# A change to a kernel

A Trainium2 kernel in raw Bass. Each change is traced through the code before it is run; then its result is given, and at the end why.

## The inputs

The reference program's inputs, by name, type and shape:

~~~text
x: float32 [50000, 160]
src: int32 [50000]
dst: int32 [50000]
edge_attr_32: float32 [50000, 32]
node_vec1: float32 [50000, 1]
L0_gnn_W1: float32 [64, 8, 64]
L0_gnn_W2: float32 [32, 8, 64]
L0_gnn_W3: float32 [64, 8, 32]
L0_gnn_W4: float32 [32, 8, 32]
L0_gnn_Wm: float32 [160, 160]
L0_gnn_bm: float32 [160]
L0_gnn_Wu: float32 [320, 160]
L0_gnn_bu: float32 [160]
~~~

## The kernel

This version passes the check below.

~~~python
import itertools
from contextlib import ExitStack
import concourse.bass as bass
from concourse import mybir
F32 = mybir.dt.float32
BF16 = mybir.dt.bfloat16
I32 = mybir.dt.int32
U32 = mybir.dt.uint32
U16 = mybir.dt.uint16
ALU = mybir.AluOpType
ACT = mybir.ActivationFunctionType
P = 128
TILES = 4
M1 = 4
NODES_A = 8
GN = P * NODES_A
AHEAD = 16
AGG_BUFS = 3
Y_BUFS = 5
GE = P * TILES
D = 160
NS, NV, DE = 64, 32, 32
ET = 10
NPROD = 22
USES = 6
ROUNDS = 7
XW = 224
MW = D + 1
SET_ROWS = 8
EPS = 1e-5
PACKED = {"ident": P, "eye4": NV, "sum": NV, "trash": TILES, "dup": 2, "w1": 4 * NS, "w2": 2 * NS, "w3": P,
          "w4": 2 * NV, "wux_a": D, "wux_b": D}
def shift(group, by, m=M1):
    j, u = group
    return j + (u + by) // m, (u + by) % m
def number(group, m=M1):
    return group[0] * m + group[1]
def at_least(group, least, m=M1):
    return not isinstance(group[0], int) or number(group, m) >= least
def run_slots(engine, slot, first, last, loop_from, loop_to, m=M1):
    assert loop_from % m == 0 and loop_to % m == 0
    for s in range(first, loop_from):
        slot((s // m, s % m))
    with engine.Fori(loop_from // m, loop_to // m) as j:
        for u in range(m):
            slot((j, u))
    for s in range(loop_to, last):
        slot((s // m, s % m))
def build(nc, x, x_rows, x_t, dst_idx, src_idx, src_row, e_rep, packed, packed_first, bu, out):
    n_nodes = x.shape[0]
    n_groups = dst_idx.shape[0]
    n_rows = (n_nodes + 2 * P + 1 + P - 1) // P * P
    full = n_nodes // GN
    rest = (n_nodes - full * GN) // NODES_A
    n_out = full + (rest > 0)
    assert rest * NODES_A + full * GN == n_nodes and n_out > AHEAD
    agg = nc.dram_tensor("agg", [n_rows, D], F32, kind="Internal").ap()
    with ExitStack() as ctx:
        def sb(name, shape, dt=F32):
            return ctx.enter_context(nc.sbuf_tensor(name, shape, dt))
        def two(name, shape, dt=F32):
            return [sb(f"{name}{u}", shape, dt) for u in range(2)]
        def four(name, shape, dt=F32):
            return [sb(f"{name}{u}", shape, dt) for u in range(M1)]
        def sem(name):
            return ctx.enter_context(nc.semaphore(name))
        packed_sb = sb("packed_sb", [P, sum(PACKED.values())])
        at = dict(zip(PACKED, itertools.accumulate([0, *PACKED.values()])))
        part = lambda name: packed_sb[:, at[name]:at[name] + PACKED[name]]
        ident_sb, eye4_sb, sum_sb = part("ident"), part("eye4"), part("sum")
        trash_sb, dup_sb = part("trash"), part("dup")
        w1_sb = part("w1").rearrange("p (t c) -> p t c", t=4)
        w2_sb = part("w2").rearrange("p (t c) -> p t c", t=2)
        w3_sb = part("w3")
        w4_sb = part("w4").rearrange("p (t c) -> p t c", t=2)
        wux_a, wux_b = part("wux_a"), part("wux_b")
        taken_bf = sb("taken_bf", [P, 1], BF16)
        wc_s = sb("wc_s", [P, D])
        wc_v = sb("wc_v", [97, D])
        start_rows = sb("start_rows", [P, SET_ROWS * D])
        dst_sb = four("dst_sb", [P, TILES], I32)
        src_sb = four("src_sb", [P, TILES], I32)
        row_sb = four("row_sb", [P, GE], U16)
        e_sb = two("e_sb", [P, ET, GE])
        xg = two("xg", [P, TILES, XW])
        spread = sb("spread", [P, TILES, 3 * P])
        A_sb = two("A_sb", [P, GE])
        prod = two("prod", [P, NPROD, GE])
        S_sb = two("S_sb", [P, GE])
        V_sb = two("V_sb", [97, GE])
        neg_src = two("neg_src", [P, TILES])
        apart = sb("apart", [P, TILES, 2 * P])
        same = two("same", [P, TILES, 2 * P])
        met = two("met", [P, 2, P], BF16)
        msg = two("msg", [P, TILES, MW])
        summed = four("summed", [P, 2, 2 * MW])
        moved = sb("moved", [P, TILES])
        row_idx = four("row_idx", [P, TILES], I32)
        stage = prod[0][:, :, :].rearrange("p n e -> p (n e)")
        wm_a, wm_b = stage[:, 0:225], stage[0:32, 225:450]
        wu2_a, wu2_b = stage[:, 450:610], stage[0:32, 610:770]
        nodes = prod[0][:, :, :].rearrange("p n e -> p (n e)")
        NB = GN * D // P
        an = [nodes[:, b * NB:(b + 1) * NB] for b in range(AGG_BUFS)]
        yn = [nodes[:, (AGG_BUFS + b) * NB:(AGG_BUFS + b + 1) * NB] for b in range(Y_BUFS)]
        homes = [e_sb[0][:, :, :], e_sb[1][:, :, :], prod[1][:, :, :]]
        xT = [home.rearrange("p n e -> p (n e)")[:, b * NB:(b + 1) * NB]
              for home, count in zip(homes, (4, 4, 8)) for b in range(count)]
        assert len(xT) == AHEAD
        stats = two("stats", [P, NODES_A, 6])
        mv = two("mv", [P, NODES_A, 2])
        eps_sb = sb("eps_sb", [P, 1])
        std = two("std", [P, NODES_A])
        rstd = two("rstd", [P, NODES_A])
        shift_n = two("shift_n", [P, NODES_A])
        ps = ctx.enter_context(nc.psum_tensor("ps", [P, 8, 512], F32))
        M_BANK, S_BANK, V_BANK, T_BANK = 0, 2, 3, 4
        msg_ps = ps[:, M_BANK:M_BANK + 2, 0:2 * MW]
        def t_bank(g, k):
            return T_BANK + (g[1] * USES + k) % 4
        consts_in = sem("consts_in")
        start_rows_in = sem("start_rows_in")
        start_rows_set = sem("start_rows_set")
        table_set = [sem(f"table_set{u}") for u in range(6)]
        dst_in = [sem(f"dst_in{u}") for u in range(M1)]
        src_in = [sem(f"src_in{u}") for u in range(M1)]
        es_in = [sem(f"es_in{u}") for u in range(M1)]
        ev_in = [sem(f"ev_in{u}") for u in range(M1)]
        x_gathered = [sem(f"x_gathered{u}") for u in range(M1)]
        scattered_a = sem("scattered_a")
        scattered_b = sem("scattered_b")
        xT_in = [sem(f"xT_in{b}") for b in range(AHEAD)]
        agg_in = [sem(f"agg_in{b}") for b in range(AGG_BUFS)]
        nodes_out = [sem(f"nodes_out{b}") for b in range(Y_BUFS)]
        pool_passed = sem("pool_passed")
        sp_passed = sem("sp_passed")
        wc_ready = sem("wc_ready")
        t_ready = sem("t_ready")
        rounds = sem("rounds")
        msg_ready = sem("msg_ready")
        summed_ready = sem("summed_ready")
        upd_ready = sem("upd_ready")
        scaled = sem("scaled")
        x_spread = sem("x_spread")
        A_copied = sem("A_copied")
        S_copied = sem("S_copied")
        V_copied = sem("V_copied")
        negated = sem("negated")
        apart_done = sem("apart_done")
        same_done = sem("same_done")
        msg_copied = sem("msg_copied")
        summed_copied = sem("summed_copied")
        std_done = sem("std_done")
        normed = sem("normed")
        setup_done = sem("setup_done")
        wc_copied = sem("wc_copied")
        multiplied = sem("multiplied")
        parts_added = sem("parts_added")
        idx_step = sem("idx_step")
        added = sem("added")
        stats_done = sem("stats_done")
        mv_done = sem("mv_done")
        dve_passed = sem("dve_passed")
        rstd_step = sem("rstd_step")
        CONSTS = 2
        PIECES = (n_rows // P + SET_ROWS - 1) // SET_ROWS
        PIECES_OUT = 6
        DVE_SETUP = 9
        def hold(engine, passed):
            engine.sem_inc(passed, 1)
        block = ctx.enter_context(nc.Block())
        @block.sync
        def _(sp):
            def load_es(g):
                if at_least(g, 2):
                    sp.wait_ge(multiplied, number(g) * USES - 2 * USES + 4)
                    hold(sp, sp_passed)
                if at_least(g, 10):
                    sp.wait_ge(scattered_a, number(g) * 32 - 5 * 32 + 32)
                    hold(sp, sp_passed)
                sp.dma_start(e_sb[g[1] % 2][:, 0:4, :], e_rep[number(g), :, 0:4, :].unsqueeze(0).to_broadcast([32, 4, 4, GE])
                             ).then_inc(es_in[g[1]], 16)
            def load_ev(g):
                if at_least(g, 2):
                    sp.wait_ge(multiplied, number(g) * USES - 2 * USES + 6)
                    hold(sp, sp_passed)
                if at_least(g, 9):
                    sp.wait_ge(scattered_a, number(g) * 32 - 4 * 32 + 16)
                    hold(sp, sp_passed)
                sp.dma_start(e_sb[g[1] % 2][:, 4:ET, :], e_rep[number(g), :, 4:ET, :].unsqueeze(0).to_broadcast([32, 4, ET - 4, GE])
                             ).then_inc(ev_in[g[1]], 16)
            def load_dst(g):
                if at_least(g, 4):
                    sp.wait_ge(x_gathered[g[1]], g[0] * 64)
                sp.dma_start(dst_sb[g[1]][:, :], dst_idx[number(g), :, :]).then_inc(dst_in[g[1]], 16)
            def load_src(g):
                if at_least(g, 4):
                    sp.wait_ge(idx_step, number(g) * 2 - 6)
                    hold(sp, sp_passed)
                    sp.wait_ge(apart_done, number(g) - 3)
                sp.dma_start(src_sb[g[1]][:, :], src_idx[number(g), :, :]).then_inc(src_in[g[1]], 16)
                sp.dma_start(row_sb[g[1]][:, :], src_row[number(g), :, :].to_broadcast([P, GE])).then_inc(src_in[g[1]], 16)
            def start_table(k):
                if k >= PIECES_OUT:
                    sp.wait_ge(table_set[k % PIECES_OUT], 16 * (k // PIECES_OUT))
                cols = slice(k * SET_ROWS * D, min((k + 1) * SET_ROWS, n_rows // P) * D)
                sp.dma_start(agg.rearrange("(p r) d -> p (r d)", p=P)[:, cols],
                             start_rows[:, 0:cols.stop - cols.start]).then_inc(table_set[k % PIECES_OUT], 16)
            def slot(s):
                live = lambda d: not isinstance(s[0], int) or 0 <= number(s) + d < n_groups
                if live(4):
                    load_dst(shift(s, 4))
                if live(1):
                    load_src(shift(s, 1))
                if live(1) and at_least(s, 1):
                    load_ev(shift(s, 1))
                if live(2):
                    load_es(shift(s, 2))
                if isinstance(s[0], int) and number(s) < 4:
                    for k in range(PIECES * (number(s) + 4) // 8, PIECES * (number(s) + 5) // 8):
                        start_table(k)
            sp.dma_start(start_rows[:, 0:D], bu.to_broadcast([P, D])).then_inc(start_rows_in, 16)
            for b in range(4):
                load_dst((0, b))
            load_es((0, 0))
            load_ev((0, 0))
            load_src((0, 0))
            sp.wait_ge(start_rows_set, 1)
            for k in range(PIECES // 8):
                start_table(k)
            load_es((0, 1))
            load_ev((0, 1))
            for k in range(PIECES // 8, PIECES // 2):
                start_table(k)
            run_slots(sp, slot, 0, n_groups, 8, (n_groups - 4) // M1 * M1)
            def load_xT(n):
                if n >= AHEAD:
                    sp.wait_ge(upd_ready, n - AHEAD + 1)
                sp.dma_start(xT[n % AHEAD], x_t[n, :, :]).then_inc(xT_in[n % AHEAD], 16)
            def load_agg(n):
                if n >= AGG_BUFS:
                    sp.wait_ge(added, n - AGG_BUFS + 1)
                parts = rest if n == full else P
                sp.dma_start(an[n % AGG_BUFS][0:parts, :],
                             agg[n * GN:n * GN + parts * NODES_A, :].rearrange("(p s) d -> p (s d)", s=NODES_A)
                             ).then_inc(agg_in[n % AGG_BUFS], 16)
            for n in range(AHEAD):
                if n == 0:
                    sp.wait_ge(multiplied, USES * (n_groups - 1))
                if n == 4:
                    sp.wait_ge(multiplied, USES * n_groups)
                if n == 8:
                    sp.wait_ge(rounds, ROUNDS * n_groups)
                if n in (0, 2, 4, 6, 8, 10, 13):
                    sp.wait_ge(scattered_a, 16 * (2 * n_groups - 6 + min(n // 2, 6)))
                load_xT(n)
            sp.wait_ge(scattered_a, 32 * n_groups)
            sp.wait_ge(scattered_b, 32 * n_groups)
            def ahead(n):
                return min(AHEAD + (n_out - AHEAD) * n // (n_out - 4), n_out)
            for n in range(n_out):
                load_agg(n)
                for m in range(ahead(max(n - 1, 0)), ahead(n)):
                    load_xT(m)
        @block.gpsimd
        def _(pool):
            def gather(g, q):
                if q == 0:
                    pool.wait_ge(dst_in[g[1]], g[0] * 16 + 16)
                    if at_least(g, 2):
                        pool.wait_ge(t_ready, number(g) * USES - 2 * USES + 1)
                        pool.wait_ge(x_spread, number(g) - 1)
                    hold(pool, pool_passed)
                nc.gpsimd.indirect_dma_start(
                    xg[g[1] % 2][:, q, :], None, x_rows,
                    bass.IndirectOffsetOnAxis(dst_sb[g[1]][:, q:q + 1].bitcast(U32), 0)
                ).then_inc(x_gathered[g[1]], 16)
            def scatter(g, q):
                if q == 0:
                    pool.wait_ge(summed_copied, number(g) + 1)
                    pool.wait_ge(idx_step, number(g) * 2 + 2)
                if q % 2 == 0:
                    if at_least(g, 1) or q:
                        pool.wait_ge(scattered_a, number(g) * 32 + q * 8)
                        pool.wait_ge(scattered_b, number(g) * 32 + q * 8)
                    else:
                        for u in range(PIECES_OUT):
                            pool.wait_ge(table_set[u], 16 * ((PIECES - u + PIECES_OUT - 1) // PIECES_OUT))
                    hold(pool, pool_passed)
                nc.gpsimd.indirect_dma_start(
                    agg, bass.IndirectOffsetOnAxis(row_idx[g[1]][:, q:q + 1].bitcast(U32), 0),
                    summed[g[1]][:, q // 2, q % 2 * MW:q % 2 * MW + D], None, compute_op=ALU.add
                ).then_inc(scattered_b if q % 2 else scattered_a, 16)
            def slot(s):
                live = lambda d: not isinstance(s[0], int) or 0 <= number(s) + d < n_groups
                for pair in range(2):
                    if live(2):
                        gather(shift(s, 2), 2 * pair)
                        gather(shift(s, 2), 2 * pair + 1)
                    if live(-3):
                        scatter(shift(s, -3), 2 * pair)
                        scatter(shift(s, -3), 2 * pair + 1)
            run_slots(pool, slot, -2, n_groups + 3, 8, (n_groups - 2) // M1 * M1)
            for n in range(n_out):
                parts = rest if n == full else P
                pool.wait_ge(normed, n + 1)
                hold(pool, pool_passed)
                pool.dma_start(out[n * GN:n * GN + parts * NODES_A, :].rearrange("(p s) d -> p (s d)", s=NODES_A),
                               yn[n % Y_BUFS][0:parts, :]).then_inc(nodes_out[n % Y_BUFS], 16)
            for b in range(Y_BUFS):
                pool.wait_ge(nodes_out[b], 16 * ((n_out - b + Y_BUFS - 1) // Y_BUFS))
        @block.scalar
        def _(act):
            act.dma_start(stage[:, 0:770], packed_first).then_inc(consts_in, 16)
            act.dma_start(packed_sb[:, :], packed).then_inc(consts_in, 16)
            act.wait_ge(consts_in, 16 * CONSTS)
            half = 0.5 ** 0.5
            nc.scalar.mul(w1_sb[:, :, :], w1_sb[:, :, :], half / (64 * 8) ** 0.5).then_inc(scaled, 1)
            nc.scalar.mul(w2_sb[:, :, :], w2_sb[:, :, :], half / (3 * 32 * 8) ** 0.5).then_inc(scaled, 1)
            nc.scalar.mul(w3_sb[:, :], w3_sb[:, :], half / (64 * 8) ** 0.5).then_inc(scaled, 1)
            nc.scalar.mul(w4_sb[:, :, :], w4_sb[:, :, :], half / (32 * 8) ** 0.5).then_inc(scaled, 1)
            def spread_x(g):
                act.wait_ge(x_gathered[g[1]], g[0] * 64 + 64)
                if at_least(g, 1):
                    act.wait_ge(t_ready, number(g) * USES - USES + 4)
                nc.scalar.activation(spread[:, :, :].rearrange("p q (c r) -> p q c r", r=4),
                                     xg[g[1] % 2][:, :, P:XW].unsqueeze(3).to_broadcast([P, TILES, 3 * NV, 4]),
                                     ACT.Copy).then_inc(x_spread, 1)
            def copy_A(g):
                act.wait_ge(t_ready, number(g) * USES + 1)
                nc.scalar.activation(A_sb[g[1] % 2][:, :], ps[:, t_bank(g, 0), :], ACT.Copy).then_inc(A_copied, 1)
            def copy_S(g):
                act.wait_ge(rounds, number(g) * ROUNDS + ROUNDS)
                if at_least(g, 2):
                    act.wait_ge(msg_ready, number(g) - 1)
                nc.scalar.activation(S_sb[g[1] % 2][:, :], ps[:, S_BANK, :], ACT.Copy).then_inc(S_copied, 1)
            def copy_V(g):
                act.wait_ge(rounds, number(g) * ROUNDS + ROUNDS)
                nc.scalar.activation(V_sb[g[1] % 2][0:96, :], ps[0:96, V_BANK, :], ACT.Copy).then_inc(V_copied, 1)
            def negate(g):
                act.wait_ge(src_in[g[1]], g[0] * 32 + 32)
                if at_least(g, 2):
                    act.wait_ge(apart_done, number(g) - 1)
                nc.scalar.activation(neg_src[g[1] % 2][:, :], src_sb[g[1]][:, :], ACT.Copy, scale=-1.0).then_inc(negated, 1)
            def find_apart(g):
                act.wait_ge(negated, number(g) + 1)
                if at_least(g, 1):
                    act.wait_ge(same_done, number(g) * 2)
                for q in range(TILES):
                    pair = row_sb[g[1]][:, q // 2 * 2 * P:q // 2 * 2 * P + 2 * P]
                    last = nc.scalar.activation(apart[:, q, :], pair, ACT.Abs, bias=neg_src[g[1] % 2][:, q:q + 1])
                last.then_inc(apart_done, 1)
            def find_same(g):
                act.wait_ge(apart_done, number(g) + 1)
                if at_least(g, 2):
                    act.wait_ge(summed_ready, number(g) - 1)
                nc.scalar.activation(same[g[1] % 2][:, :, :], apart[:, :, :], ACT.Relu, bias=1.0,
                                     scale=-1.0).then_inc(same_done, 1)
                nc.scalar.activation(met[g[1] % 2][:, :, :], apart[:, 0:TILES:2, P:2 * P], ACT.Relu, bias=1.0,
                                     scale=-1.0).then_inc(same_done, 1)
            def copy_msg(g):
                act.wait_ge(msg_ready, number(g) + 1)
                if at_least(g, 2):
                    act.wait_ge(summed_ready, number(g) - 1)
                nc.scalar.activation(msg[g[1] % 2][:, :, 0:D].rearrange("p (a b) d -> p a b d", a=2),
                                     msg_ps.rearrange("p a (b d) -> p a b d", b=2)[:, :, :, 0:D],
                                     ACT.Copy).then_inc(msg_copied, 1)
            def copy_summed(g):
                act.wait_ge(summed_ready, number(g) + 1)
                if at_least(g, 4):
                    act.wait_ge(scattered_a, number(g) * 32 - 96)
                    act.wait_ge(scattered_b, number(g) * 32 - 96)
                nc.scalar.activation(summed[g[1]][:, :, :], msg_ps, ACT.Copy).then_inc(summed_copied, 1)
            def slot(s):
                live = lambda d: not isinstance(s[0], int) or 0 <= number(s) + d < n_groups
                if live(-2):
                    copy_S(shift(s, -2))
                    copy_V(shift(s, -2))
                    find_apart(shift(s, -2))
                if live(1):
                    spread_x(shift(s, 1))
                if live(-2):
                    find_same(shift(s, -2))
                    copy_msg(shift(s, -2))
                if live(-1):
                    negate(shift(s, -1))
                if live(1):
                    copy_A(shift(s, 1))
                if live(-2):
                    copy_summed(shift(s, -2))
            run_slots(act, slot, -1, n_groups + 2, 8, (n_groups - 1) // M1 * M1)
            def normalize(n):
                parts, y, v = rest if n == full else P, yn[n % Y_BUFS], n % 2
                act.wait_ge(rstd_step, n * 2 + 2)
                for q in range(NODES_A):
                    cols = slice(q * D, (q + 1) * D)
                    last = nc.scalar.activation(y[0:parts, cols], y[0:parts, cols], ACT.Identity,
                                                bias=shift_n[v][0:parts, q:q + 1], scale=rstd[v][0:parts, q:q + 1])
                last.then_inc(normed, 1)
            def root(n):
                parts, v = rest if n == full else P, n % 2
                act.wait_ge(mv_done, (n + 1) * NODES_A)
                if n >= 2:
                    act.wait_ge(rstd_step, n * 2 - 2)
                nc.scalar.activation(std[v][0:parts], mv[v][0:parts, :, 1], ACT.Sqrt,
                                     bias=eps_sb[0:parts, :]).then_inc(std_done, 1)
            for n in range(n_out):
                if n:
                    normalize(n - 1)
                root(n)
            normalize(n_out - 1)
        @block.vector
        def _(dve):
            nc.vector.memset(taken_bf[:, :], 2.0 ** 104).then_inc(setup_done, 1)
            dve.wait_ge(start_rows_in, 16)
            nc.vector.tensor_copy(start_rows[:, D:SET_ROWS * D].rearrange("p (r d) -> p r d", d=D),
                                  start_rows[:, 0:D].unsqueeze(1).to_broadcast([P, SET_ROWS - 1, D])
                                  ).then_inc(start_rows_set, 1)
            nc.vector.memset(eps_sb[:, :], EPS).then_inc(setup_done, 1)
            for u in range(2):
                nc.vector.memset(V_sb[u][96:97, :], 1.0).then_inc(setup_done, 1)
            dve.wait_ge(consts_in, 16 * CONSTS)
            for u in range(2):
                nc.vector.tensor_copy(msg[u][:, :, D], dup_sb[:, 0:1].to_broadcast([P, TILES])).then_inc(setup_done, 1)
            nc.vector.scalar_tensor_tensor(wux_a[:, 0:P], ident_sb[:, :], 2.0, wux_a[:, 0:P],
                                           ALU.mult, ALU.add).then_inc(setup_done, 1)
            nc.vector.scalar_tensor_tensor(wux_b[:, P:D], eye4_sb[:, :], 2.0, wux_b[:, P:D],
                                           ALU.mult, ALU.add).then_inc(setup_done, 1)
            dve.wait_ge(wc_ready, 1)
            nc.vector.tensor_copy(wc_s[:, :], ps[:, M_BANK, 0:D]).then_inc(wc_copied, 1)
            nc.vector.tensor_copy(wc_v[:, :], ps[0:97, M_BANK + 1, 0:D]).then_inc(wc_copied, 1)
            dve.wait_ge(setup_done, DVE_SETUP - 1)
            nc.vector.memset(moved[:, :], 0.0).then_inc(setup_done, 1)
            def times_xs(g):
                dve.wait_ge(A_copied, number(g) + 1)
                dve.wait_ge(es_in[g[1]], g[0] * 16 + 16)
                if at_least(g, 2):
                    dve.wait_ge(rounds, number(g) * ROUNDS - 2 * ROUNDS + 4)
                nc.vector.tensor_tensor(prod[g[1] % 2][:, 0:4, :],
                                        ps[:, t_bank(g, 0), :].unsqueeze(1).to_broadcast([P, 4, GE]),
                                        e_sb[g[1] % 2][:, 0:4, :], ALU.mult).then_inc(multiplied, 1)
            def times_xv(g, i):
                dve.wait_ge(t_ready, number(g) * USES + 2 + i)
                if i == 0:
                    dve.wait_ge(ev_in[g[1]], g[0] * 16 + 16)
                    if at_least(g, 2):
                        dve.wait_ge(rounds, number(g) * ROUNDS - ROUNDS)
                edge = e_sb[g[1] % 2][:, 0:6 + 2 * i, :] if i == 0 else e_sb[g[1] % 2][:, 0:ET, :]
                pairs = edge.rearrange("p (a b) e -> p a (b e)", b=2)
                nc.vector.tensor_tensor(prod[g[1] % 2][:, 4 + 4 * i:8 + 4 * i, :].rearrange("p (a b) e -> p a b e", b=2),
                                        ps[:, t_bank(g, 1 + i), :].unsqueeze(1).unsqueeze(1).to_broadcast([P, 2, 2, GE]),
                                        pairs[:, 0:3 + i:2 + i, :].rearrange("p a (b e) -> p a b e", b=2),
                                        ALU.mult).then_inc(multiplied, 1)
            def times_y(g):
                dve.wait_ge(t_ready, number(g) * USES + 6)
                first = t_bank(g, 4)
                nc.vector.tensor_tensor(prod[g[1] % 2][:, 16:22, :].rearrange("p (f i) e -> p f i e", f=2),
                                        ps[:, first:first + 2, :].unsqueeze(2).to_broadcast([P, 2, 3, GE]),
                                        e_sb[g[1] % 2][:, 4:ET, :].rearrange("p (i f) e -> p f i e", f=2),
                                        ALU.mult).then_inc(multiplied, 2)
            def add_parts(g, step):
                dve.wait_ge(multiplied, number(g) * USES + 3 + step)
                if step == 0:
                    total, more = prod[g[1] % 2][:, 6:8, :], prod[g[1] % 2][:, 10:12, :]
                else:
                    dve.wait_ge(parts_added, number(g) * 2 + 1)
                    total, more = prod[g[1] % 2][:, 6, :], prod[g[1] % 2][:, 14, :]
                nc.vector.tensor_tensor(total, total, more, ALU.add).then_inc(parts_added, 1)
            def rows(g, step):
                n = number(g)
                if step == 0:
                    dve.wait_ge(summed_copied, n + 1)
                    if at_least(g, 1):
                        dve.wait_ge(idx_step, n * 2)
                    nc.vector.scalar_tensor_tensor(moved[:, :].rearrange("p (a b) -> p a b", a=2),
                                                   summed[g[1]][:, :, D:2 * MW:MW], dup_sb[:, 1:2],
                                                   trash_sb[:, :].rearrange("p (a b) -> p a b", a=2),
                                                   ALU.is_ge, ALU.mult).then_inc(idx_step, 1)
                    return
                dve.wait_ge(idx_step, n * 2 + 1)
                dve.wait_ge(src_in[g[1]], g[0] * 32 + 32)
                if at_least(g, 4):
                    dve.wait_ge(scattered_a, n * 32 - 96)
                    dve.wait_ge(scattered_b, n * 32 - 96)
                nc.vector.tensor_tensor(row_idx[g[1]][:, :], moved[:, :], src_sb[g[1]][:, :],
                                        ALU.max).then_inc(idx_step, 1)
            dve.wait_ge(setup_done, DVE_SETUP)
            def slot(s):
                live = lambda d: not isinstance(s[0], int) or 0 <= number(s) + d < n_groups
                if live(0):
                    times_xs(s)
                if live(-3):
                    rows(shift(s, -3), 0)
                    rows(shift(s, -3), 1)
                if live(0):
                    times_xv(s, 0)
                    times_xv(s, 1)
                    times_xv(s, 2)
                    add_parts(s, 0)
                    times_y(s)
                    add_parts(s, 1)
            run_slots(dve, slot, 0, n_groups + 3, 8, n_groups // M1 * M1)
            def add_agg(n):
                parts, b = rest if n == full else P, 4 * (n % 2)
                dve.wait_ge(upd_ready, n + 1)
                dve.wait_ge(agg_in[n % AGG_BUFS], 16 * (n // AGG_BUFS) + 16)
                if n >= Y_BUFS:
                    dve.wait_ge(nodes_out[n % Y_BUFS], 16 * (n // Y_BUFS))
                nc.vector.tensor_tensor(yn[n % Y_BUFS][0:parts].rearrange("p (a e) -> p a e", a=4),
                                        ps[0:parts, b:b + 4, 0:2 * D],
                                        an[n % AGG_BUFS][0:parts].rearrange("p (a e) -> p a e", a=4),
                                        ALU.add).then_inc(added, 1)
            def scale_and_shift(n):
                parts, v = rest if n == full else P, n % 2
                dve.wait_ge(std_done, n + 1)
                if n >= 2:
                    dve.wait_ge(normed, n - 1)
                nc.vector.reciprocal(rstd[v][0:parts], std[v][0:parts]).then_inc(rstd_step, 1)
                dve.wait_ge(rstd_step, n * 2 + 1)
                nc.vector.scalar_tensor_tensor(shift_n[v][0:parts], mv[v][0:parts, :, 0], -1.0,
                                               rstd[v][0:parts], ALU.mult, ALU.mult).then_inc(rstd_step, 1)
            def moments(n):
                parts, v, y = rest if n == full else P, n % 2, yn[n % Y_BUFS]
                dve.wait_ge(added, n + 1)
                for q in range(NODES_A):
                    nc.vector.bn_stats(stats[v][0:parts, q, :], y[0:parts, q * D:(q + 1) * D]).then_inc(stats_done, 1)
                if n >= 2:
                    dve.wait_ge(rstd_step, n * 2 - 2)
                for q in range(NODES_A):
                    dve.wait_ge(stats_done, n * NODES_A + q + 1)
                    nc.vector.bn_aggr(mv[v][0:parts, q, :], stats[v][0:parts, q, :]).then_inc(mv_done, 1)
            for n in range(n_out):
                add_agg(n)
                if n:
                    scale_and_shift(n - 1)
                moments(n)
            scale_and_shift(n_out - 1)
        @block.tensor
        def _(pe):
            pe.wait_ge(consts_in, 16 * CONSTS)
            nc.tensor.matmul(ps[:, M_BANK, 0:D], wm_a[:, 0:P], wu2_a, start=True, stop=False)
            nc.tensor.matmul(ps[:, M_BANK, 0:D], wm_b[:, 0:P], wu2_b, start=False, stop=True)
            nc.tensor.matmul(ps[0:97, M_BANK + 1, 0:D], wm_a[:, P:225], wu2_a, start=True, stop=False)
            nc.tensor.matmul(ps[0:97, M_BANK + 1, 0:D], wm_b[:, P:225], wu2_b, start=False,
                             stop=True).then_inc(wc_ready, 1)
            pe.wait_ge(wc_copied, 2)
            pe.wait_ge(setup_done, DVE_SETUP)
            pe.wait_ge(scaled, 4)
            def bank_free(g, k):
                if not isinstance(g[0], int) or number(g) * USES + k >= 4:
                    pe.wait_ge(multiplied, number(g) * USES + k - 3)
            def transpose_xs(g):
                pe.wait_ge(x_gathered[g[1]], g[0] * 64 + 64)
                bank_free(g, 0)
                for q in range(TILES):
                    last = nc.tensor.transpose(ps[:, t_bank(g, 0), q * P:(q + 1) * P], xg[g[1] % 2][:, q, 0:P],
                                               ident_sb[:, :])
                last.then_inc(t_ready, 1)
            def transpose_xv(g, i):
                pe.wait_ge(x_spread, number(g) + 1)
                bank_free(g, 1 + i)
                for q in range(TILES):
                    last = nc.tensor.transpose(ps[:, t_bank(g, 1 + i), q * P:(q + 1) * P],
                                               spread[:, q, i * P:(i + 1) * P], ident_sb[:, :])
                last.then_inc(t_ready, 1)
            def times_w3(g):
                pe.wait_ge(A_copied, number(g) + 1)
                bank_free(g, 5)
                for f in range(2):
                    nc.tensor.matmul(ps[:, t_bank(g, 4 + f), :], w3_sb[64 * f:64 * f + 64, :],
                                     A_sb[g[1] % 2][64 * f:64 * f + 64, :], start=True, stop=True).then_inc(t_ready, 1)
            def vectors(g, i, tile, w, start=False, stop=False):
                return nc.tensor.matmul(ps[32 * i:32 * i + 32, V_BANK, :], w, prod[g[1] % 2][:, tile, :],
                                        start=start, stop=stop)
            def scalars(g, quarter, k, half, start=False, stop=False):
                tile = (0, 1, 2, 3, 6, 7, 15)[k]
                w = w1_sb[:, k, :] if k < 4 else w2_sb[:, min(k - 4, 1), :]
                return nc.tensor.matmul(ps[32 * quarter:32 * quarter + 32, S_BANK, :], w[:, 32 * half:32 * half + 32],
                                        prod[g[1] % 2][:, tile, :], start=start, stop=stop)
            def round_w1(g):
                pe.wait_ge(multiplied, number(g) * USES + 1)
                if at_least(g, 1):
                    pe.wait_ge(S_copied, number(g))
                for quarter in range(3):
                    scalars(g, quarter, quarter, 1, start=True)
                scalars(g, 3, 0, 0, start=True).then_inc(rounds, 1)
            def round_w4(g, f):
                if f == 0:
                    pe.wait_ge(multiplied, number(g) * USES + 4)
                    if at_least(g, 1):
                        pe.wait_ge(V_copied, number(g))
                for i in range(3):
                    vectors(g, i, 4 + 4 * i + f, w4_sb[:, f, :], start=f == 0)
                scalars(g, 3, 1 + f, 0).then_inc(rounds, 1)
            def round_w2(g):
                pe.wait_ge(parts_added, number(g) * 2 + 2)
                for quarter in range(3):
                    scalars(g, quarter, 3 + quarter, 1, stop=quarter > 0)
                scalars(g, 3, 3, 0).then_inc(rounds, 1)
            def round_y(g, f):
                if f == 0:
                    pe.wait_ge(multiplied, number(g) * USES + 6)
                for i in range(3):
                    vectors(g, i, 16 + 3 * f + i, sum_sb[:, :], stop=f == 1)
                scalars(g, 3, 4 + f, 0).then_inc(rounds, 1)
            def round_rest(g):
                scalars(g, 0, 6, 1, stop=True)
                scalars(g, 3, 6, 0, stop=True).then_inc(rounds, 1)
            def messages(g):
                pe.wait_ge(S_copied, number(g) + 1)
                pe.wait_ge(V_copied, number(g) + 1)
                if at_least(g, 1):
                    pe.wait_ge(summed_copied, number(g))
                for q in range(TILES):
                    to = msg_ps[:, q // 2, q % 2 * MW:q % 2 * MW + D]
                    nc.tensor.matmul(to, S_sb[g[1] % 2][:, q * P:(q + 1) * P], wc_s[:, :], start=True, stop=False)
                    last = nc.tensor.matmul(to, V_sb[g[1] % 2][:, q * P:(q + 1) * P], wc_v[:, :], start=False, stop=True)
                last.then_inc(msg_ready, 1)
            def sum_same(g):
                pe.wait_ge(msg_copied, number(g) + 1)
                pe.wait_ge(same_done, number(g) * 2 + 2)
                eq, m = same[g[1] % 2], msg[g[1] % 2]
                for pair in range(2):
                    a, b = 2 * pair, 2 * pair + 1
                    nc.tensor.matmul(msg_ps[:, pair, 0:MW], eq[:, a, 0:P], m[:, a, :], start=True, stop=False)
                    nc.tensor.matmul(msg_ps[:, pair, 0:D], eq[:, b, 0:P], m[:, b, 0:D], start=False, stop=True)
                    nc.tensor.matmul(msg_ps[:, pair, MW:2 * MW], eq[:, b, P:2 * P], m[:, b, :], start=True, stop=False)
                    last = nc.tensor.matmul(msg_ps[:, pair, 2 * MW - 1:2 * MW], met[g[1] % 2][:, pair, :], taken_bf[:, :],
                                            start=False, stop=True)
                last.then_inc(summed_ready, 1)
            def slot(s):
                live = lambda d: not isinstance(s[0], int) or 0 <= number(s) + d < n_groups
                before, two_before, after = shift(s, -1), shift(s, -2), shift(s, 1)
                if live(0):
                    transpose_xv(s, 1)
                    transpose_xv(s, 2)
                if live(-1):
                    round_w1(before)
                    round_w4(before, 0)
                if live(-2):
                    messages(two_before)
                if live(0):
                    times_w3(s)
                if live(-1):
                    round_w4(before, 1)
                if live(1):
                    transpose_xs(after)
                if live(-1):
                    round_w2(before)
                if live(1):
                    transpose_xv(after, 0)
                if live(-2):
                    sum_same(two_before)
                if live(-1):
                    round_y(before, 0)
                    round_y(before, 1)
                    round_rest(before)
            run_slots(pe, slot, -1, n_groups + 2, 8, (n_groups - 1) // M1 * M1)
            pe.wait_ge(summed_copied, n_groups)
            for n in range(n_out):
                pe.wait_ge(xT_in[n % AHEAD], 16 * (n // AHEAD) + 16)
                if n >= 2:
                    pe.wait_ge(added, n - 1)
                for half in range(2):
                    for r in range(4):
                        to = ps[:, 4 * (n % 2) + r, half * D:(half + 1) * D]
                        q = 2 * r + half
                        nc.tensor.matmul(to, xT[n % AHEAD][:, q * P:(q + 1) * P], wux_a[:, :], start=True, stop=False)
                    for r in range(4):
                        to = ps[:, 4 * (n % 2) + r, half * D:(half + 1) * D]
                        rows, cols = slice(32 * r, 32 * r + 32), slice(GN + half * P, GN + half * P + P)
                        last = nc.tensor.matmul(to, xT[n % AHEAD][rows, cols], wux_b[rows, :], start=False, stop=True)
                last.then_inc(upd_ready, 1)
def component(tile, r):
    return 4 * (r >= 2) + (tile + 2 * (r & 1)) % 4
def constants(n_nodes):
    import numpy as np
    r = np.arange(P)
    sum_select = (r[:, None] // 4 == np.arange(NV)[None, :]).astype(np.float32)
    weight = 3.0 ** (64 - r)
    trash = n_nodes + 1 + r[:, None] + P * (np.arange(TILES)[None, :] % 2)
    return {"ident": np.eye(P, dtype=np.float32), "eye4": np.tile(np.eye(NV, dtype=np.float32), (4, 1)),
            "sum": sum_select, "dup": np.stack([weight, 2 * weight], 1).astype(np.float32),
            "trash": trash.astype(np.float32)}
def kernel(x, src, dst, edge_attr_32, node_vec1, L0_gnn_W1, L0_gnn_W2, L0_gnn_W3, L0_gnn_W4,
           L0_gnn_Wm, L0_gnn_bm, L0_gnn_Wu, L0_gnn_bu):
    import numpy as np
    import concourse.bacc as bacc
    from concourse.bass_utils import run_bass_kernel_spmd
    x, src, dst, e = (np.asarray(a) for a in (x, src, dst, edge_attr_32))
    W1, W2, W3, W4, Wm, bm, Wu, bu = (np.asarray(a) for a in (
        L0_gnn_W1, L0_gnn_W2, L0_gnn_W3, L0_gnn_W4, L0_gnn_Wm, L0_gnn_bm, L0_gnn_Wu, L0_gnn_bu))
    n_nodes, n_edges = x.shape[0], src.shape[0]
    assert n_nodes < 2 ** 16
    groups = (n_edges + GE - 1) // GE
    pad = groups * GE - n_edges
    src_p = np.concatenate([src, np.full(pad, n_nodes, src.dtype)])
    dst_p = np.concatenate([dst, np.zeros(pad, dst.dtype)])
    e_p = np.concatenate([e, np.zeros((pad, DE), e.dtype)])
    vec = 64 + 3 * np.arange(NV)[None, :] + np.arange(3)[:, None]
    rows = np.concatenate([Wm[32:64]] * 3 + [Wm[0:32], Wm[vec.reshape(-1)], bm[None, :]])
    ahead = (np.arange(NS) + 2) % NS
    cols = np.concatenate([np.arange(NS), ahead, vec.reshape(-1)])
    es = np.array([[component(t, r) for t in range(4)] for r in range(4)])
    ev = np.array([[8 + 3 * (4 * f + r) + i for i in range(3) for f in range(2)] for r in range(4)])
    e_t = e_p.reshape(groups, P, TILES, DE).transpose(0, 3, 2, 1).reshape(groups, DE, GE)
    p = np.arange(P)
    xs_of = np.concatenate([np.arange(NS), ahead])
    node_groups = (n_nodes + GN - 1) // GN
    x_p = np.concatenate([x, np.zeros((node_groups * GN - n_nodes, D), x.dtype)]
                         ).reshape(node_groups, P, 4, 2, D)
    parts = {
        "w1": np.stack([W1[xs_of, es[p % 4, t]] for t in range(4)], 1),
        "w2": np.stack([W2[p // 4, 4 * f + p % 4] for f in range(2)], 1),
        "w3": np.concatenate([W3[:, 0:4].transpose(0, 2, 1).reshape(NS, P),
                              W3[ahead][:, 4:8].transpose(0, 2, 1).reshape(NS, P)]),
        "w4": np.stack([W4[p // 4, es[p % 4, f]] for f in range(2)], 1),
        "wux_a": Wu[:P], "wux_b": np.tile(Wu[P:D], (4, 1)),
        **constants(n_nodes),
    }
    wm_t = rows.T
    low = lambda a: np.concatenate([a, np.zeros((P - a.shape[0], a.shape[1]), a.dtype)])
    arrays = {
        "x": x,
        "x_rows": x[:, cols],
        "x_t": np.concatenate([
            x_p[..., :P].transpose(0, 4, 2, 3, 1).reshape(node_groups, P, GN),
            x_p[..., P:].transpose(0, 2, 4, 3, 1).reshape(node_groups, P, 2 * P)], axis=2),
        "dst_idx": dst_p.reshape(groups, P, TILES),
        "src_idx": src_p.reshape(groups, P, TILES),
        "src_row": src_p.reshape(groups, P, TILES).transpose(0, 2, 1).reshape(groups, 1, GE).astype(np.uint16),
        "e_rep": e_t[:, np.concatenate([es, ev], 1), :],
        "packed": np.concatenate([parts[name].reshape(P, PACKED[name]) for name in PACKED], 1),
        "packed_first": np.concatenate([wm_t[:P], low(wm_t[P:]), Wu[D:D + P], low(Wu[D + P:])], 1),
        "bu": bu.reshape(1, D),
    }
    nc = bacc.Bacc("TRN2", target_bir_lowering=False, num_devices=1)
    feeds, aps = {}, []
    for name, a in arrays.items():
        a = np.ascontiguousarray(a)
        feeds[f"in_{name}"] = a
        aps.append(nc.dram_tensor(f"in_{name}", a.shape, mybir.dt.from_np(a.dtype), kind="ExternalInput").ap())
    out = nc.dram_tensor("out", [n_nodes, D], F32, kind="ExternalOutput").ap()
    build(nc, *aps, out)
    result = run_bass_kernel_spmd(nc, [feeds], core_ids=[0])
    return result.results[0]["out"]
~~~

## The check

Each version is built for the chip and then run in the instruction-level simulator with its race detector on. The run must end, and the outputs must be finite and agree with the reference within bounds. A version can fail by a data race, a semaphore race, a deadlock, NaN or inf, wrong values, a read of memory that it has not written, or a refusal by the build. The simulator fills memory that was never written with NaN and refuses most reads of bytes that still belong to an earlier tile.

## Change 1, to the kernel above

~~~diff
--- before.py
+++ after.py
@@ -11,7 +11,10 @@
 ACT = mybir.ActivationFunctionType
 P = 128
 TILES = 4
-M1 = 4
+M1 = 8
+LATE = 8
+FIRST = 8
+EVERY = 4
 NODES_A = 8
 GN = P * NODES_A
 AHEAD = 16
@@ -37,6 +40,9 @@
     return group[0] * m + group[1]
 def at_least(group, least, m=M1):
     return not isinstance(group[0], int) or number(group, m) >= least
+def pairs_by(s, half, pairs):
+    late = max(0, LATE - max(0, s - FIRST) // EVERY)
+    return min(max(2 * (s - 3) + half + 1 - late, 0), pairs)
 def run_slots(engine, slot, first, last, loop_from, loop_to, m=M1):
     assert loop_from % m == 0 and loop_to % m == 0
     for s in range(first, loop_from):
@@ -61,6 +67,8 @@
         def two(name, shape, dt=F32):
             return [sb(f"{name}{u}", shape, dt) for u in range(2)]
         def four(name, shape, dt=F32):
+            return [sb(f"{name}{u}", shape, dt) for u in range(4)]
+        def eight(name, shape, dt=F32):
             return [sb(f"{name}{u}", shape, dt) for u in range(M1)]
         def sem(name):
             return ctx.enter_context(nc.semaphore(name))
@@ -78,8 +86,8 @@
         wc_s = sb("wc_s", [P, D])
         wc_v = sb("wc_v", [97, D])
         start_rows = sb("start_rows", [P, SET_ROWS * D])
-        dst_sb = four("dst_sb", [P, TILES], I32)
-        src_sb = four("src_sb", [P, TILES], I32)
+        dst_sb = eight("dst_sb", [P, TILES], I32)
+        src_sb = eight("src_sb", [P, TILES], I32)
         row_sb = four("row_sb", [P, GE], U16)
         e_sb = two("e_sb", [P, ET, GE])
         xg = two("xg", [P, TILES, XW])
@@ -93,9 +101,9 @@
         same = two("same", [P, TILES, 2 * P])
         met = two("met", [P, 2, P], BF16)
         msg = two("msg", [P, TILES, MW])
-        summed = four("summed", [P, 2, 2 * MW])
+        summed = eight("summed", [P, 2, 2 * MW])
         moved = sb("moved", [P, TILES])
-        row_idx = four("row_idx", [P, TILES], I32)
+        row_idx = eight("row_idx", [P, TILES], I32)
         stage = prod[0][:, :, :].rearrange("p n e -> p (n e)")
         wm_a, wm_b = stage[:, 0:225], stage[0:32, 225:450]
         wu2_a, wu2_b = stage[:, 450:610], stage[0:32, 610:770]
@@ -165,6 +173,7 @@
         CONSTS = 2
         PIECES = (n_rows // P + SET_ROWS - 1) // SET_ROWS
         PIECES_OUT = 6
+        PIECES_FIRST = 12
         DVE_SETUP = 9
         def hold(engine, passed):
             engine.sem_inc(passed, 1)
@@ -175,8 +184,12 @@
                 if at_least(g, 2):
                     sp.wait_ge(multiplied, number(g) * USES - 2 * USES + 4)
                     hold(sp, sp_passed)
+                if isinstance(g[0], int):
+                    landed = 16 * pairs_by(number(g) - 2, 1, 2 * n_groups) if number(g) >= 10 else 0
+                else:
+                    landed = number(g) * 32 - 5 * 32 + 32
                 if at_least(g, 10):
-                    sp.wait_ge(scattered_a, number(g) * 32 - 5 * 32 + 32)
+                    sp.wait_ge(scattered_a, landed)
                     hold(sp, sp_passed)
                 sp.dma_start(e_sb[g[1] % 2][:, 0:4, :], e_rep[number(g), :, 0:4, :].unsqueeze(0).to_broadcast([32, 4, 4, GE])
                              ).then_inc(es_in[g[1]], 16)
@@ -184,22 +197,27 @@
                 if at_least(g, 2):
                     sp.wait_ge(multiplied, number(g) * USES - 2 * USES + 6)
                     hold(sp, sp_passed)
+                if isinstance(g[0], int):
+                    landed = 16 * pairs_by(number(g) - 1, 0, 2 * n_groups) if number(g) >= 9 else 0
+                else:
+                    landed = number(g) * 32 - 4 * 32 + 16
                 if at_least(g, 9):
-                    sp.wait_ge(scattered_a, number(g) * 32 - 4 * 32 + 16)
+                    sp.wait_ge(scattered_a, landed)
                     hold(sp, sp_passed)
                 sp.dma_start(e_sb[g[1] % 2][:, 4:ET, :], e_rep[number(g), :, 4:ET, :].unsqueeze(0).to_broadcast([32, 4, ET - 4, GE])
                              ).then_inc(ev_in[g[1]], 16)
             def load_dst(g):
-                if at_least(g, 4):
+                if at_least(g, M1):
                     sp.wait_ge(x_gathered[g[1]], g[0] * 64)
                 sp.dma_start(dst_sb[g[1]][:, :], dst_idx[number(g), :, :]).then_inc(dst_in[g[1]], 16)
             def load_src(g):
+                if at_least(g, M1):
+                    sp.wait_ge(idx_step, number(g) * 2 - 14)
+                    hold(sp, sp_passed)
                 if at_least(g, 4):
-                    sp.wait_ge(idx_step, number(g) * 2 - 6)
-                    hold(sp, sp_passed)
                     sp.wait_ge(apart_done, number(g) - 3)
                 sp.dma_start(src_sb[g[1]][:, :], src_idx[number(g), :, :]).then_inc(src_in[g[1]], 16)
-                sp.dma_start(row_sb[g[1]][:, :], src_row[number(g), :, :].to_broadcast([P, GE])).then_inc(src_in[g[1]], 16)
+                sp.dma_start(row_sb[g[1] % 4][:, :], src_row[number(g), :, :].to_broadcast([P, GE])).then_inc(src_in[g[1]], 16)
             def start_table(k):
                 if k >= PIECES_OUT:
                     sp.wait_ge(table_set[k % PIECES_OUT], 16 * (k // PIECES_OUT))
@@ -212,13 +230,19 @@
                     load_dst(shift(s, 4))
                 if live(1):
                     load_src(shift(s, 1))
+                early = isinstance(s[0], int) and number(s) < 8
                 if live(1) and at_least(s, 1):
                     load_ev(shift(s, 1))
+                if early:
+                    start_pieces(2 * number(s))
                 if live(2):
                     load_es(shift(s, 2))
-                if isinstance(s[0], int) and number(s) < 4:
-                    for k in range(PIECES * (number(s) + 4) // 8, PIECES * (number(s) + 5) // 8):
-                        start_table(k)
+                if early:
+                    start_pieces(2 * number(s) + 1)
+            def start_pieces(part):
+                rest_of = PIECES - PIECES_FIRST
+                for k in range(PIECES_FIRST + rest_of * part // 16, PIECES_FIRST + rest_of * (part + 1) // 16):
+                    start_table(k)
             sp.dma_start(start_rows[:, 0:D], bu.to_broadcast([P, D])).then_inc(start_rows_in, 16)
             for b in range(4):
                 load_dst((0, b))
@@ -226,13 +250,13 @@
             load_ev((0, 0))
             load_src((0, 0))
             sp.wait_ge(start_rows_set, 1)
-            for k in range(PIECES // 8):
+            for k in range(PIECES_FIRST // 2):
                 start_table(k)
             load_es((0, 1))
             load_ev((0, 1))
-            for k in range(PIECES // 8, PIECES // 2):
+            for k in range(PIECES_FIRST // 2, PIECES_FIRST):
                 start_table(k)
-            run_slots(sp, slot, 0, n_groups, 8, (n_groups - 4) // M1 * M1)
+            run_slots(sp, slot, 0, n_groups, FIRST + LATE * EVERY, (n_groups - 4) // M1 * M1)
             def load_xT(n):
                 if n >= AHEAD:
                     sp.wait_ge(upd_ready, n - AHEAD + 1)
@@ -297,10 +321,15 @@
                     if live(2):
                         gather(shift(s, 2), 2 * pair)
                         gather(shift(s, 2), 2 * pair + 1)
-                    if live(-3):
+                    if isinstance(s[0], int):
+                        due = pairs_by(number(s), pair, 2 * n_groups)
+                        for n in range(pairs_by(number(s) - (not pair), not pair, 2 * n_groups), due):
+                            scatter((n // 2 // M1, n // 2 % M1), n % 2 * 2)
+                            scatter((n // 2 // M1, n // 2 % M1), n % 2 * 2 + 1)
+                    else:
                         scatter(shift(s, -3), 2 * pair)
                         scatter(shift(s, -3), 2 * pair + 1)
-            run_slots(pool, slot, -2, n_groups + 3, 8, (n_groups - 2) // M1 * M1)
+            run_slots(pool, slot, -2, n_groups + 3, FIRST + LATE * EVERY, (n_groups - 2) // M1 * M1)
             for n in range(n_out):
                 parts = rest if n == full else P
                 pool.wait_ge(normed, n + 1)
@@ -347,7 +376,7 @@
                 if at_least(g, 1):
                     act.wait_ge(same_done, number(g) * 2)
                 for q in range(TILES):
-                    pair = row_sb[g[1]][:, q // 2 * 2 * P:q // 2 * 2 * P + 2 * P]
+                    pair = row_sb[g[1] % 4][:, q // 2 * 2 * P:q // 2 * 2 * P + 2 * P]
                     last = nc.scalar.activation(apart[:, q, :], pair, ACT.Abs, bias=neg_src[g[1] % 2][:, q:q + 1])
                 last.then_inc(apart_done, 1)
             def find_same(g):
@@ -367,9 +396,9 @@
                                      ACT.Copy).then_inc(msg_copied, 1)
             def copy_summed(g):
                 act.wait_ge(summed_ready, number(g) + 1)
-                if at_least(g, 4):
-                    act.wait_ge(scattered_a, number(g) * 32 - 96)
-                    act.wait_ge(scattered_b, number(g) * 32 - 96)
+                if at_least(g, M1):
+                    act.wait_ge(scattered_a, number(g) * 32 - 224)
+                    act.wait_ge(scattered_b, number(g) * 32 - 224)
                 nc.scalar.activation(summed[g[1]][:, :, :], msg_ps, ACT.Copy).then_inc(summed_copied, 1)
             def slot(s):
                 live = lambda d: not isinstance(s[0], int) or 0 <= number(s) + d < n_groups
@@ -388,7 +417,7 @@
                     copy_A(shift(s, 1))
                 if live(-2):
                     copy_summed(shift(s, -2))
-            run_slots(act, slot, -1, n_groups + 2, 8, (n_groups - 1) // M1 * M1)
+            run_slots(act, slot, -1, n_groups + 2, 2 * M1, (n_groups - 1) // M1 * M1)
             def normalize(n):
                 parts, y, v = rest if n == full else P, yn[n % Y_BUFS], n % 2
                 act.wait_ge(rstd_step, n * 2 + 2)
@@ -479,9 +508,9 @@
                     return
                 dve.wait_ge(idx_step, n * 2 + 1)
                 dve.wait_ge(src_in[g[1]], g[0] * 32 + 32)
-                if at_least(g, 4):
-                    dve.wait_ge(scattered_a, n * 32 - 96)
-                    dve.wait_ge(scattered_b, n * 32 - 96)
+                if at_least(g, M1):
+                    dve.wait_ge(scattered_a, n * 32 - 224)
+                    dve.wait_ge(scattered_b, n * 32 - 224)
                 nc.vector.tensor_tensor(row_idx[g[1]][:, :], moved[:, :], src_sb[g[1]][:, :],
                                         ALU.max).then_inc(idx_step, 1)
             dve.wait_ge(setup_done, DVE_SETUP)
@@ -499,7 +528,7 @@
                     add_parts(s, 0)
                     times_y(s)
                     add_parts(s, 1)
-            run_slots(dve, slot, 0, n_groups + 3, 8, n_groups // M1 * M1)
+            run_slots(dve, slot, 0, n_groups + 3, 2 * M1, n_groups // M1 * M1)
             def add_agg(n):
                 parts, b = rest if n == full else P, 4 * (n % 2)
                 dve.wait_ge(upd_ready, n + 1)
~~~

### Trace

1. Hunks in order.
   - `M1` goes from 4 to 8; `LATE = 8`, `FIRST = 8`, `EVERY = 4` are new.
   - `pairs_by(s, half, pairs)` is new.
   - `four` is fixed at 4; `eight` makes `M1` buffers. `dst_sb`, `src_sb`, `summed`, `row_idx` become eight; `row_sb` stays four, indexed `g[1] % 4`.
   - `PIECES_FIRST = 12`; table pieces are spread over SP slots 0 to 7.
   - `load_es` and `load_ev` take `landed` from `pairs_by` in unrolled slots, from the old formula in the loop.
   - `load_dst`, `load_src`, `copy_summed` and `rows` reuse buffers at distance 8.
   - Pool's unrolled slots scatter by `pairs_by`; its loop keeps `scatter(shift(s, -3), ...)`.
   - SP and Pool loops start at `FIRST + LATE * EVERY` = 40, ACT and DVE at 16; PE stays at 8.

2. Space. Bytes per partition: packed 4376, taken 2, wc 1280, start_rows 5120, dst and src 256, row 4096, e 40960, xg 7168, spread 6144, A 4096, prod 90112, S and V 8192, neg 32, apart 4096, same 8192, met 1024, msg 5152, summed 8 × 2576 = 20608, moved 16, row_idx 128, node statistics 580 with eps and std. The sum comes to about 211,630, and adding the three 64-byte pairs std, rstd and shift_n separately (stats 384, mv 128, eps 4, 192) gives 708 instead of 580, so 211,758. The Trainium skill's SBUF page gives about 208 KiB usable, 212,992 bytes. About 1.2 KB is left; 32-byte rounding of each tensor would cost about 660. It fits, narrowly.

3. Semaphores. Five lists grow from 4 to 8 entries, 40 in all; the other declarations number 65. The total of 105 is below the 256 the skill gives.

4. Index arithmetic with `M1 = 8`. `t_bank` uses `(g[1] * 6 + k) % 4`; one trip of 8 slots advances 48, a multiple of 4, so banks match `number * 6 + k`. Parity `g[1] % 2` and `g[1] % 4` equal `number % 2` and `number % 4`. Loop starts 8, 16 and 40 are multiples of 8. This closes.

5. Reuse distances. `load_src` waits `idx_step` at `2g - 14`, which is `2(g - 8) + 2`, the second row step of group g−8. `row_sb` is held by `apart_done >= g - 3`, group g−4 finished. `copy_summed` waits `32g - 224`, which is `32(g - 8) + 32` on both scatter semaphores, so all four scatters of group g−8 have landed. `rows` uses the same number for `row_idx`. `load_dst` waits `x_gathered[g[1]]` at `g[0] * 64`, the earlier user's four gathers. All of these cover the old reader.

6. The start. Is the table finished before the first scatter? `pairs_by(7, 0)` = 2·4 + 0 + 1 − 8 = 1, so Pool's first scatter is at slot 7, and `scatter` for group 0 waits every `table_set`. SP issues its last pieces in slot 7 after `load_es(9)`, which needs `multiplied >= 46`, group 7's work. Group 7 was gathered in Pool slot 5, ahead of that wait. SP's waits up to there name no scatter: `at_least(g, 10)` is false for 9 and `at_least(g, 9)` false for 8. No cycle here.

7. SP throttle, unrolled. At slot 8, `load_es(10)` waits 16·`pairs_by(8, 1)` = 16·4 = 64, and Pool has issued pairs 0 to 3 by slot 8, half 1. Pool's gathers of group 10 need group 8's transposes and spread and group 10's `dst_in`, loaded by SP in slot 6, so the wait is met. ACT at slot s needs 2(s − 9) pairs in `copy_summed`, and Pool has at least 2(s − 6) by then. Closed for slots 8 to 39.

8. Pool's catch-up, by hand. `late` is 8 for s up to 11, 7 for 12 to 15, and so on. At s = 12, half 0, the range runs from `pairs_by(11, 1)` = 16 + 2 − 8 = 10 to `pairs_by(12, 0)` = 18 + 1 − 7 = 12, so two pairs go out. Each drop of `late` is repaid in the slot where it drops. With `late` starting at 8 there are eight drops: s = 12, 16, 20, 24, 28, 32, 36 and 40.

9. The hand-over at 40. The last drop is at s = 40, but the unrolled range is `range(first, loop_from)` with `loop_from` 40, so its last slot is 39. Does slot 39 leave the lag at zero? `late` there is 8 − 31 // 4 = 8 − 7 = 1. `pairs_by(39, 1)` = 72 + 2 − 1 = 73, so pairs 0 to 72 are issued. Pair 72 is group 36, q = 0 and 1. Pair 73, group 36 with q = 2 and 3, is still owed.

10. The loop's first trip, j = 5, u = 0, takes the `else` branch: `scatter(shift(s, -3), 0)`, group 37, q = 0. That is pair 74. The unrolled branch at slot 40 would have covered pairs 73 and 74, but it is not taken there, since `s[0]` is the loop variable. So pair 73 is never issued.

11. What meets the skipped pair? `scatter` for group 37, q = 0 executes `pool.wait_ge(scattered_a, number(g) * 32 + q * 8)`, which is 37·32 = 1184. The 73 issued pairs raise `scattered_a` to 73·16 = 1168. Only Pool's scatters increment it, and Pool is standing at this wait. The value cannot come, and `scattered_b` is short by the same 16. SP's `load_ev(41)` at slot 40 wants 16·75 = 1200, so it stops too, and the other engines starve.

12. Condition. The loop has trips only if `(n_groups - 2) // M1 * M1` exceeds 40, that is `n_groups` of at least 50, or 25,089 edges and up. The inputs print 50,000 edges (`src`), so `n_groups` is 98 and the loop has trips.

13. Tail, briefly. After the loop, `pairs_by(L - 1, 1)` = 2(L − 3) agrees with the loop's last pair, and `pairs_by(n_groups + 2, 1)` clips at `2 * n_groups`. Only the entry to the loop is off by one.

14. Weighing. Buffer reuse, banks, semaphores and space close, though space is narrow. The certain fault is the pair dropped between unrolled slot 39 and loop slot 40. It is on every schedule, and the wait for 1184 stops Pool before any wrong sum could be written out. The forecast is a hang.

Verdict before the run: it deadlocks (chance of passing: 4 in 100).

### Result

The version deadlocked.

~~~text
DeadlockException: Deadlock detected!
simulate(): machine quiescent with 29 timeline(s) still parked — deadlock:
  Core 0: PL waits for an instruction of its own.
  The program has branches, so an instruction said to be still to come may never run.
  Core 0: PL is stuck at I-3002 (EventSemaphore, just before kernel.py:314): scattered_a (Sem149) is 1168 and must be >= 1184. PL I-3005 (DMACopy, kernel.py:314) would add 16, but comes 2 instructions after this wait, on the same engine; 25 more instructions would add to it.
  Core 0: DVE is stuck at I-5697 (RegisterAlu, just before kernel.py:479): ev_in1 (Sem134) is 80 and must be >= 96. SP I-836 (DMACopy, kernel.py:207) would add 16, but comes 2 instructions after I-829, where SP is stuck; 2 more instructions would add to it.
  Core 0: SP is stuck at I-829 (EventSemaph
~~~

## Trying a fix

Steps 9 to 11 found it: PL's 1168 against 1184 is the unissued pair 73; DVE's `ev_in1` is group 41, behind SP, whose line is cut. `late` must be 0 at slot 39; mending `pairs_by` moves Pool's scatters and SP's `landed` together.

~~~diff
--- before.py
+++ after.py
@@ -42,5 +42,5 @@
     return not isinstance(group[0], int) or number(group, m) >= least
 def pairs_by(s, half, pairs):
-    late = max(0, LATE - max(0, s - FIRST) // EVERY)
+    late = max(0, LATE - max(0, s + 1 - FIRST) // EVERY)
     return min(max(2 * (s - 3) + half + 1 - late, 0), pairs)
 def run_slots(engine, slot, first, last, loop_from, loop_to, m=M1):
~~~

`late` now drops at slots 11, 15, up to 39, so `pairs_by(39, 1)` is 74 and the loop's first scatter, pair 74, finds 1184. Slot 7 still issues pair 0 alone, and no slot scatters a group nearer than the loop's three behind. SP's waits follow the same counts. No tensor or semaphore is added. The remaining risk is a race or stall in the loop and tail, which the hang kept from running; their counts agree. Chance of passing: 85 in 100.

The patched version passed the check.

The pass bears out the forecast that the hang ends; the patched version was not run on a chip. The patch cures the fault: pair 73 is now issued before the loop, and no wait is added or taken away. Each step of the catch-up comes one slot earlier, so the most lag is held one slot less. "Slot 7 still issues pair 0 alone" is false: `pairs_by(7, 1)` is 2, so slot 7 issues pair 1 too.

## Why change 1 failed

A loop body with the fixed offset `scatter(shift(s, -3), ...)` is right only if the slots before it have issued exactly `2 * (s - 3)` pairs at its first slot. Before the change, Pool's unrolled slots and its loop ran that same line, so the offset agreed at any entry. With `pairs_by` the lag must be gone in the last unrolled slot. By the code's own arithmetic a chip would hang too (not run).

The trace in hindsight. The forecast was right. Steps 9 to 11 decided it, and their counts hold.

Step 8 is false in "Each drop of `late` is repaid in the slot where it drops": the last of the eight, at 40, is not repaid, as steps 9 and 10 then show.

The failing run's stop in the loop's first scatter shows that the loop was entered. The space doubt of step 2 is settled as far as the build goes: both the failing and the patched version reached the simulator. The patched version's pass agrees with step 13 that the tail's counts close.

To carry over. When unrolled slots with a shrinking lag hand over to a loop with a fixed offset, evaluate the lag at the last unrolled slot and check that the next item is exactly the loop's first.
